# Setup phase: load order and semaphores of the relative-position bias chain in `load_weights`

A Trainium2 kernel in raw Bass, reviewed for correctness before it was run.

## The reference

~~~python
import numpy as np
import jax
import jax.numpy as jnp
def _softmax(x, axis=-1):
    return jax.nn.softmax(x, axis=axis)
def _gelu(x):
    return jax.nn.gelu(x, approximate=True)
def _silu(x):
    return jax.nn.silu(x)
def _sigmoid(x):
    return jax.nn.sigmoid(x)
def _layernorm(x, axis=-1, eps=1e-05):
    m = jnp.mean(x, axis=axis, keepdims=True)
    v = jnp.var(x, axis=axis, keepdims=True)
    return (x - m) / jnp.sqrt(v + eps)
def _scatter_add(tgt, idx, src, axis=0):
    return tgt.at[idx].add(src)
def _segment_sum(src, seg, n):
    return jax.ops.segment_sum(src, seg, n)
kernel_name = 'mk_seq_preln_d2_jaxref_r8_af146f'
def setup_inputs(seed: int=0):
    np.random.seed(seed)
    _w = jnp.asarray
    def _L0_attn_setup():
        import math
        import jax, jax.numpy as jnp
        import numpy as np
        NUM_BUCKETS = 32
        MAX_DISTANCE = 128
        HEADS = 16
        D_MODEL = 128
        SEQ = 128
        BATCH = 4
        SCALE = (D_MODEL // HEADS) ** (-0.5)
        def _rel_pos_bucket_causal(seq_len):
            pos = jnp.arange(seq_len)
            n = jnp.maximum(pos[:, None] - pos[None, :], 0)
            max_exact = NUM_BUCKETS // 2
            val_large = max_exact + (jnp.log(jnp.maximum(n, 1).astype(jnp.float32) / max_exact) / math.log(MAX_DISTANCE / max_exact) * (NUM_BUCKETS - max_exact)).astype(jnp.int32)
            val_large = jnp.minimum(val_large, NUM_BUCKETS - 1)
            return jnp.where(n < max_exact, n, val_large)
        key = jax.random.key(seed)
        ks = jax.random.split(key, 6)
        s = 0.02
        return {'x': jax.random.normal(ks[0], (BATCH, SEQ, D_MODEL), jnp.float32), 'Wq': jax.random.normal(ks[1], (D_MODEL, D_MODEL), jnp.float32) * s, 'bq': jnp.zeros((D_MODEL,), jnp.float32), 'Wk': jax.random.normal(ks[2], (D_MODEL, D_MODEL), jnp.float32) * s, 'bk': jnp.zeros((D_MODEL,), jnp.float32), 'Wv': jax.random.normal(ks[3], (D_MODEL, D_MODEL), jnp.float32) * s, 'bv': jnp.zeros((D_MODEL,), jnp.float32), 'Wo': jax.random.normal(ks[4], (D_MODEL, D_MODEL), jnp.float32) * s, 'bo': jnp.zeros((D_MODEL,), jnp.float32), 'rel_emb': jax.random.normal(ks[5], (NUM_BUCKETS, HEADS), jnp.float32) * s}
    _L0_attn_in = _L0_attn_setup()
    def _L0_ffn_setup():
        import jax, jax.numpy as jnp
        import numpy as np
        LATENT = 128
        LEAF_W = 64
        DEPTH = 4
        N_LEAVES = 2 ** DEPTH
        N_NODES = 2 ** DEPTH - 1
        B, S = (4, 256)
        def _fff_params(key, prefix):
            ks = jax.random.split(key, 4)
            d, h, l, n = (LATENT, LEAF_W, N_LEAVES, N_NODES)
            s_in = 1.0 / np.sqrt(d).astype(np.float32)
            s_h = 1.0 / np.sqrt(h).astype(np.float32)
            return {f'{prefix}_node_w': jax.random.normal(ks[0], (n, d), jnp.float32) * s_in, f'{prefix}_node_b': jax.random.normal(ks[1], (n,), jnp.float32) * s_in, f'{prefix}_w1': jax.random.normal(ks[2], (l, d, h), jnp.float32) * s_in, f'{prefix}_b1': jnp.zeros((l, h), jnp.float32), f'{prefix}_w2': jax.random.normal(ks[3], (l, h, d), jnp.float32) * s_h, f'{prefix}_b2': jnp.zeros((l, d), jnp.float32)}
        def _fff(x, node_w, node_b, w1, b1, w2, b2):
            Bx, Sx, D = x.shape
            xf = x.reshape(-1, D)
            N = xf.shape[0]
            cur = jnp.zeros((N,), jnp.int32)
            for _ in range(DEPTH):
                pw = node_w[cur]
                score = jnp.einsum('nd,nd->n', xf, pw) + node_b[cur]
                cur = 2 * cur + 1 + (score >= 0).astype(jnp.int32)
            leaf = cur - N_NODES
            sel = jax.nn.one_hot(leaf, N_LEAVES, dtype=xf.dtype)
            hidden_all = jax.nn.relu(jnp.einsum('nd,ldh->lnh', xf, w1) + b1[:, None, :])
            hidden = hidden_all * sel.T[:, :, None]
            out = jnp.einsum('lnh,lho->no', hidden, w2) + sel @ b2
            return out.reshape(Bx, Sx, D)
        key = jax.random.key(seed)
        kx, kq, kk, kv = jax.random.split(key, 4)
        inp = {'x': jax.random.normal(kx, (B, S, LATENT), jnp.float32)}
        inp.update(_fff_params(kq, 'q'))
        inp.update(_fff_params(kk, 'k'))
        inp.update(_fff_params(kv, 'v'))
        return inp
    _L0_ffn_in = _L0_ffn_setup()
    def _L1_attn_setup():
        import jax, jax.numpy as jnp
        import numpy as np
        import math
        DIM = 128
        HEADS = 16
        HEAD_DIM = DIM // HEADS
        B, N = (1, 512)
        key = jax.random.key(seed)
        k1, k2, k3, k4 = jax.random.split(key, 4)
        content = jax.random.normal(k1, (B, N, DIM), dtype=jnp.float32)
        Wq = jnp.eye(DIM, dtype=jnp.float32) + 0.02 * jax.random.normal(k2, (DIM, DIM), dtype=jnp.float32)
        Wk = jnp.eye(DIM, dtype=jnp.float32) + 0.02 * jax.random.normal(k3, (DIM, DIM), dtype=jnp.float32)
        Wv = jnp.eye(DIM, dtype=jnp.float32) + 0.02 * jax.random.normal(k4, (DIM, DIM), dtype=jnp.float32)
        return {'content': content, 'Wq': Wq, 'Wk': Wk, 'Wv': Wv}
    _L1_attn_in = _L1_attn_setup()
    def _L1_ffn_setup():
        import jax, jax.numpy as jnp
        import numpy as np
        DIM = 128
        def _reference_tuple_inner(x, W_r, W_k, W_v, mu_r, mu_k):
            B, T, C = x.shape
            x_prev = jnp.concatenate([jnp.zeros((B, 1, C), x.dtype), x[:, :-1, :]], axis=1)
            xr = mu_r * x + (1.0 - mu_r) * x_prev
            xk = mu_k * x + (1.0 - mu_k) * x_prev
            r = jax.nn.sigmoid(jnp.einsum('btc,dc->btd', xr, W_r))
            k = jnp.einsum('btc,dc->btd', xk, W_k)
            k_act = jnp.square(jax.nn.relu(k))
            out = r * jnp.einsum('btc,dc->btd', k_act, W_v)
            new_state = x[:, -1, :]
            return (out, new_state)
        key = jax.random.key(seed)
        ks = jax.random.split(key, 6)
        B, T, C = (8, 256, DIM)
        x = jax.random.normal(ks[0], (B, T, C), dtype=jnp.float32)
        s = 1.0 / np.sqrt(C)
        W_r = jax.random.uniform(ks[1], (C, C), jnp.float32, -s, s)
        W_k = jax.random.uniform(ks[2], (C, C), jnp.float32, -s, s)
        W_v = jax.random.uniform(ks[3], (C, C), jnp.float32, -s, s)
        mu_r = jax.random.uniform(ks[4], (C,), jnp.float32)
        mu_k = jax.random.uniform(ks[5], (C,), jnp.float32)
        return {'x': x, 'W_r': W_r, 'W_k': W_k, 'W_v': W_v, 'mu_r': mu_r, 'mu_k': mu_k}
    _L1_ffn_in = _L1_ffn_setup()
    _d = {'L0_attn_x': _L0_attn_in['x'], 'L0_attn_Wq': _L0_attn_in['Wq'], 'L0_attn_bq': _L0_attn_in['bq'], 'L0_attn_Wk': _L0_attn_in['Wk'], 'L0_attn_bk': _L0_attn_in['bk'], 'L0_attn_Wv': _L0_attn_in['Wv'], 'L0_attn_bv': _L0_attn_in['bv'], 'L0_attn_Wo': _L0_attn_in['Wo'], 'L0_attn_bo': _L0_attn_in['bo'], 'L0_attn_rel_emb': _L0_attn_in['rel_emb'], 'L0_ffn_q_node_w': _L0_ffn_in['q_node_w'], 'L0_ffn_q_node_b': _L0_ffn_in['q_node_b'], 'L0_ffn_q_w1': _L0_ffn_in['q_w1'], 'L0_ffn_q_b1': _L0_ffn_in['q_b1'], 'L0_ffn_q_w2': _L0_ffn_in['q_w2'], 'L0_ffn_q_b2': _L0_ffn_in['q_b2'], 'L0_ffn_k_node_w': _L0_ffn_in['k_node_w'], 'L0_ffn_k_node_b': _L0_ffn_in['k_node_b'], 'L0_ffn_k_w1': _L0_ffn_in['k_w1'], 'L0_ffn_k_b1': _L0_ffn_in['k_b1'], 'L0_ffn_k_w2': _L0_ffn_in['k_w2'], 'L0_ffn_k_b2': _L0_ffn_in['k_b2'], 'L0_ffn_v_node_w': _L0_ffn_in['v_node_w'], 'L0_ffn_v_node_b': _L0_ffn_in['v_node_b'], 'L0_ffn_v_w1': _L0_ffn_in['v_w1'], 'L0_ffn_v_b1': _L0_ffn_in['v_b1'], 'L0_ffn_v_w2': _L0_ffn_in['v_w2'], 'L0_ffn_v_b2': _L0_ffn_in['v_b2'], 'L1_attn_Wq': _L1_attn_in['Wq'], 'L1_attn_Wk': _L1_attn_in['Wk'], 'L1_attn_Wv': _L1_attn_in['Wv'], 'L1_ffn_W_r': _L1_ffn_in['W_r'], 'L1_ffn_W_k': _L1_ffn_in['W_k'], 'L1_ffn_W_v': _L1_ffn_in['W_v'], 'L1_ffn_mu_r': _L1_ffn_in['mu_r'], 'L1_ffn_mu_k': _L1_ffn_in['mu_k']}
    _x0 = _d['L0_attn_x']
    _d['L0_attn_x'] = jax.random.normal(jax.random.fold_in(jax.random.key(seed), 1), (4, 1024, 128), dtype=_x0.dtype)
    del _x0
    return _d
def reference(L0_attn_x, L0_attn_Wq, L0_attn_bq, L0_attn_Wk, L0_attn_bk, L0_attn_Wv, L0_attn_bv, L0_attn_Wo, L0_attn_bo, L0_attn_rel_emb, L0_ffn_q_node_w, L0_ffn_q_node_b, L0_ffn_q_w1, L0_ffn_q_b1, L0_ffn_q_w2, L0_ffn_q_b2, L0_ffn_k_node_w, L0_ffn_k_node_b, L0_ffn_k_w1, L0_ffn_k_b1, L0_ffn_k_w2, L0_ffn_k_b2, L0_ffn_v_node_w, L0_ffn_v_node_b, L0_ffn_v_w1, L0_ffn_v_b1, L0_ffn_v_w2, L0_ffn_v_b2, L1_attn_Wq, L1_attn_Wk, L1_attn_Wv, L1_ffn_W_r, L1_ffn_W_k, L1_ffn_W_v, L1_ffn_mu_r, L1_ffn_mu_k):
    def _L0_attn_ref(x, Wq, bq, Wk, bk, Wv, bv, Wo, bo, rel_emb):
        import math
        import jax, jax.numpy as jnp
        import numpy as np
        NUM_BUCKETS = 32
        MAX_DISTANCE = 128
        HEADS = 16
        D_MODEL = 128
        SEQ = 128
        BATCH = 4
        SCALE = (D_MODEL // HEADS) ** (-0.5)
        def _rel_pos_bucket_causal(seq_len):
            pos = jnp.arange(seq_len)
            n = jnp.maximum(pos[:, None] - pos[None, :], 0)
            max_exact = NUM_BUCKETS // 2
            val_large = max_exact + (jnp.log(jnp.maximum(n, 1).astype(jnp.float32) / max_exact) / math.log(MAX_DISTANCE / max_exact) * (NUM_BUCKETS - max_exact)).astype(jnp.int32)
            val_large = jnp.minimum(val_large, NUM_BUCKETS - 1)
            return jnp.where(n < max_exact, n, val_large)
        b, n, d = x.shape
        h, hd = (HEADS, d // HEADS)
        q = (x @ Wq.T + bq).reshape(b, n, h, hd).transpose(0, 2, 1, 3)
        k = (x @ Wk.T + bk).reshape(b, n, h, hd).transpose(0, 2, 1, 3)
        v = (x @ Wv.T + bv).reshape(b, n, h, hd).transpose(0, 2, 1, 3)
        sim = jnp.einsum('bhid,bhjd->bhij', q, k)
        rp_bucket = _rel_pos_bucket_causal(n)
        bias = rel_emb[rp_bucket]
        sim = sim + jnp.transpose(bias, (2, 0, 1)) * SCALE
        i = jnp.arange(n)
        causal = jnp.where(i[None, :] > i[:, None], -jnp.inf, 0.0).astype(sim.dtype)
        sim = sim + causal
        attn = jax.nn.softmax(sim, axis=-1)
        out = jnp.einsum('bhij,bhjd->bhid', attn, v)
        out = out.transpose(0, 2, 1, 3).reshape(b, n, d)
        return out @ Wo.T + bo
    def _L0_ffn_ref(x, q_node_w, q_node_b, q_w1, q_b1, q_w2, q_b2, k_node_w, k_node_b, k_w1, k_b1, k_w2, k_b2, v_node_w, v_node_b, v_w1, v_b1, v_w2, v_b2):
        import jax, jax.numpy as jnp
        import numpy as np
        LATENT = 128
        LEAF_W = 64
        DEPTH = 4
        N_LEAVES = 2 ** DEPTH
        N_NODES = 2 ** DEPTH - 1
        B, S = (4, 256)
        def _fff_params(key, prefix):
            ks = jax.random.split(key, 4)
            d, h, l, n = (LATENT, LEAF_W, N_LEAVES, N_NODES)
            s_in = 1.0 / np.sqrt(d).astype(np.float32)
            s_h = 1.0 / np.sqrt(h).astype(np.float32)
            return {f'{prefix}_node_w': jax.random.normal(ks[0], (n, d), jnp.float32) * s_in, f'{prefix}_node_b': jax.random.normal(ks[1], (n,), jnp.float32) * s_in, f'{prefix}_w1': jax.random.normal(ks[2], (l, d, h), jnp.float32) * s_in, f'{prefix}_b1': jnp.zeros((l, h), jnp.float32), f'{prefix}_w2': jax.random.normal(ks[3], (l, h, d), jnp.float32) * s_h, f'{prefix}_b2': jnp.zeros((l, d), jnp.float32)}
        def _fff(x, node_w, node_b, w1, b1, w2, b2):
            Bx, Sx, D = x.shape
            xf = x.reshape(-1, D)
            N = xf.shape[0]
            cur = jnp.zeros((N,), jnp.int32)
            for _ in range(DEPTH):
                pw = node_w[cur]
                score = jnp.einsum('nd,nd->n', xf, pw) + node_b[cur]
                cur = 2 * cur + 1 + (score >= 0).astype(jnp.int32)
            leaf = cur - N_NODES
            sel = jax.nn.one_hot(leaf, N_LEAVES, dtype=xf.dtype)
            hidden_all = jax.nn.relu(jnp.einsum('nd,ldh->lnh', xf, w1) + b1[:, None, :])
            hidden = hidden_all * sel.T[:, :, None]
            out = jnp.einsum('lnh,lho->no', hidden, w2) + sel @ b2
            return out.reshape(Bx, Sx, D)
        q = _fff(x, q_node_w, q_node_b, q_w1, q_b1, q_w2, q_b2)
        k = _fff(x, k_node_w, k_node_b, k_w1, k_b1, k_w2, k_b2)
        v = _fff(x, v_node_w, v_node_b, v_w1, v_b1, v_w2, v_b2)
        scale = 1.0 / np.sqrt(LATENT).astype(np.float32)
        attn = jax.nn.softmax(jnp.einsum('bqd,bkd->bqk', q, k) * scale, axis=-1)
        return jnp.einsum('bqk,bkd->bqd', attn, v)
    def _L1_attn_ref(content, Wq, Wk, Wv):
        import jax, jax.numpy as jnp
        import numpy as np
        import math
        DIM = 128
        HEADS = 16
        HEAD_DIM = DIM // HEADS
        B, N = (1, 512)
        b, n, d = content.shape
        Q = (content @ Wq).reshape(b, n, HEADS, HEAD_DIM)
        K = (content @ Wk).reshape(b, n, HEADS, HEAD_DIM)
        V = (content @ Wv).reshape(b, n, HEADS, HEAD_DIM)
        scores = jnp.einsum('bqhd,bkhd->bhqk', Q, K) / math.sqrt(HEAD_DIM)
        alpha = jax.nn.softmax(scores, axis=-1)
        causal = jnp.tril(jnp.ones((n, n), dtype=bool))
        alpha = jnp.where(causal, alpha, jnp.zeros((), dtype=alpha.dtype))
        Y = jnp.einsum('bhqk,bkhd->bqhd', alpha, V).reshape(b, n, d)
        return Y
    def _L1_ffn_ref(x, W_r, W_k, W_v, mu_r, mu_k):
        import jax, jax.numpy as jnp
        import numpy as np
        DIM = 128
        def _reference_tuple_inner(x, W_r, W_k, W_v, mu_r, mu_k):
            B, T, C = x.shape
            x_prev = jnp.concatenate([jnp.zeros((B, 1, C), x.dtype), x[:, :-1, :]], axis=1)
            xr = mu_r * x + (1.0 - mu_r) * x_prev
            xk = mu_k * x + (1.0 - mu_k) * x_prev
            r = jax.nn.sigmoid(jnp.einsum('btc,dc->btd', xr, W_r))
            k = jnp.einsum('btc,dc->btd', xk, W_k)
            k_act = jnp.square(jax.nn.relu(k))
            out = r * jnp.einsum('btc,dc->btd', k_act, W_v)
            new_state = x[:, -1, :]
            return (out, new_state)
        return _reference_tuple_inner(x, W_r, W_k, W_v, mu_r, mu_k)[0]
    x = L0_attn_x
    x = x + _L0_attn_ref(_layernorm(x, axis=-1), L0_attn_Wq, L0_attn_bq, L0_attn_Wk, L0_attn_bk, L0_attn_Wv, L0_attn_bv, L0_attn_Wo, L0_attn_bo, L0_attn_rel_emb)
    x = x + _L0_ffn_ref(_layernorm(x, axis=-1), L0_ffn_q_node_w, L0_ffn_q_node_b, L0_ffn_q_w1, L0_ffn_q_b1, L0_ffn_q_w2, L0_ffn_q_b2, L0_ffn_k_node_w, L0_ffn_k_node_b, L0_ffn_k_w1, L0_ffn_k_b1, L0_ffn_k_w2, L0_ffn_k_b2, L0_ffn_v_node_w, L0_ffn_v_node_b, L0_ffn_v_w1, L0_ffn_v_b1, L0_ffn_v_w2, L0_ffn_v_b2)
    x = x + _L1_attn_ref(_layernorm(x, axis=-1), L1_attn_Wq, L1_attn_Wk, L1_attn_Wv)
    x = x + _L1_ffn_ref(_layernorm(x, axis=-1), L1_ffn_W_r, L1_ffn_W_k, L1_ffn_W_v, L1_ffn_mu_r, L1_ffn_mu_k)
    return x
_drawn_inputs = setup_inputs
def setup_inputs(seed=0):
    import zlib
    import numpy as np
    out = dict(_drawn_inputs(seed))
    spreads = {'L0_attn_bq': (0.0, 0.8),
     'L0_attn_bk': (0.0, 0.8),
     'L0_attn_bv': (0.0, 0.1),
     'L0_attn_bo': (0.0, 0.1),
     'L0_ffn_q_b1': (0.0, 0.8),
     'L0_ffn_q_b2': (0.0, 0.8),
     'L0_ffn_k_b1': (0.0, 0.8),
     'L0_ffn_k_b2': (0.0, 0.8),
     'L0_ffn_v_b1': (0.0, 0.43),
     'L0_ffn_v_b2': (0.0, 0.1)}
    factors = {'L0_attn_Wq': 8.0,
     'L0_attn_Wk': 8.0,
     'L0_attn_Wv': 8.0,
     'L0_attn_rel_emb': 8.0,
     'L0_ffn_q_node_w': 4.807,
     'L0_ffn_q_node_b': 8.0,
     'L0_ffn_q_w1': 5.562,
     'L0_ffn_q_w2': 4.578,
     'L0_ffn_k_node_w': 4.636,
     'L0_ffn_k_node_b': 8.0,
     'L0_ffn_k_w1': 5.5,
     'L0_ffn_k_w2': 4.613,
     'L1_ffn_W_r': 4.015,
     'L1_ffn_mu_r': 8.0}
    for name, (base, spread) in spreads.items():
        noise = np.random.default_rng([zlib.crc32(name.encode()), seed]).standard_normal(out[name].shape)
        drawn = base * np.exp(spread * noise) if base else spread * noise
        out[name] = jnp.asarray(drawn.astype(out[name].dtype))
    for name, factor in factors.items():
        out[name] = (out[name] * factor).astype(out[name].dtype)
    return out
~~~

## The kernel before

This version passed the check below.

Parts that the change does not touch are left out, as marked.

~~~python
from contextlib import ExitStack
import concourse.bass as bass
from concourse import mybir
ALU = mybir.AluOpType
ACT = mybir.ActivationFunctionType
AXX = mybir.AxisListType.X
F32, F32R = mybir.dt.float32, mybir.dt.float32r
BF16 = mybir.dt.bfloat16
P = 128
B = 4
T = 1024
D = 128
HEADS = 16
HD = D // HEADS
NT = B * T // P
TPB = T // P
CH = 512
TPC = CH // P
CPB = T // CH
NCH = B * T // CH
EPS = 1e-5
PARTS = 3
SROWS = PARTS * PARTS * HD
MROW = 96
HSZ = PARTS * HD * T
BUCKETS = 32
MAX_DIST = 128
NEAR = 2 * P
ERW = 3 * P
NEG = -1.0e30
HEAD_SCALE = HD ** -0.5
LEAVES = 16
NODES = 15
DEPTH = 4
LW = 64
FF = 3
HID = LEAVES * LW // P
SELROW = 64
VW = 32
class Mem:
    def __init__(self, nc, ctx, tag):
        self.nc, self.ctx, self.tag = nc, ctx, tag
    def sb(self, name, shape, dt=F32):
        return self.ctx.enter_context(self.nc.sbuf_tensor(f"{self.tag}_{name}", shape, dt))
    def ps(self, name, shape, dt=F32):
        return self.ctx.enter_context(self.nc.psum_tensor(f"{self.tag}_{name}", shape, dt))
    def sem(self, name):
        return self.nc.alloc_semaphore(name=f"{self.tag}_{name}")
class Steps:
    def __init__(self, eng, sem, base=0):
        self.eng, self.sem, self.base, self.n = eng, sem, base, 0
    def did(self, ins):
        self.n += 1
        return ins.then_inc(self.sem, 1)
    def settle(self):
        self.eng.wait_ge(self.sem, self.base + self.n)
    def settle_alone(self, passed):
        wait_alone(self.eng, self.sem, self.base + self.n, passed)
def wait_alone(eng, sem, value, passed):
    eng.wait_ge(sem, value)
    eng.sem_inc(passed, 1)
def load_weights(nc, m, g, ins):
    wnat = m.sb("wnat", [P, 7, D])
    nodes_nat = m.sb("nodes_nat", [FF * NODES, D])
    rel = m.sb("rel", [BUCKETS, HEADS])
    onehot = m.sb("onehot", [BUCKETS, ERW])
    erow = m.sb("erow", [HEADS, ERW])
    identf = g["identf"]
    ebrev = m.sb("ebrev", [P, HEADS, NEAR])
    flip = m.sb("flip", [P, P])
    b2f = m.sb("b2f", [P, FF, D])
    b2d = m.sb("b2d", [P, FF, D])
    psW = m.ps("psW", [P, 8, D])
    psN = m.ps("psN", [P, 512])
    psE = m.ps("psE", [P, 512])
    psF = [m.ps(f"psF{i}", [P, CH]) for i in range(2)]
    flipped, flip_taken = m.sem("flipped"), m.sem("flip_taken")
    loaded_x, loaded_w, loaded_misc = m.sem("loaded_x"), m.sem("loaded_w"), m.sem("loaded_misc")
    loaded_b2 = m.sem("loaded_b2")
    made, zeroed = m.sem("made"), m.sem("zeroed")
    transposed, bias_ready, erow_ready = m.sem("transposed"), m.sem("bias_ready"), m.sem("erow_ready")
    erow_stored, eb_loaded = m.sem("erow_stored"), m.sem("eb_loaded")
    copied, split = m.sem("copied"), m.sem("split")
    squares = ["L0_attn_Wq", "L0_attn_Wk", "L0_attn_Wv", "L0_attn_Wo", "L1_ffn_W_r", "L1_ffn_W_k", "L1_ffn_W_v"]
    def bcast(name, parts=P):
        a = ins[name]
        n = 1
        for s in a.shape:
            n *= s
        return bass.AP(a.tensor, 0, [[0, parts], [1, n]])
    def column(name):
        return ins[name].rearrange("(d o) -> d o", o=1)
    W_N = len(squares) + FF
    with nc.Block() as block:
        @block.sync
        def _(sp):
            for i, name in enumerate(squares):
                sp.dma_start(wnat[:, i, :], ins[name]).then_inc(loaded_w, 16)
            for f, n in enumerate("qkv"):
                sp.dma_start(nodes_nat[f * NODES:(f + 1) * NODES, :], ins[f"L0_ffn_{n}_node_w"]).then_inc(loaded_w, 16)
            sp.dma_start(rel[:, :], ins["L0_attn_rel_emb"]).then_inc(loaded_misc, 16)
            sp.dma_start(onehot[:, :], ins["bucket_onehot"]).then_inc(loaded_misc, 16)
            x_t = ins["L0_attn_x"].rearrange("b (t p) d -> p (b t) d", p=P)
            for b in range(B):
                sp.dma_start(g["x"][:, b * TPB:(b + 1) * TPB, :], x_t[:, b * TPB:(b + 1) * TPB, :]).then_inc(loaded_x, 16)
            for i, name in enumerate(["L1_attn_Wq", "L1_attn_Wk", "L1_attn_Wv"]):
                sp.dma_start(g["w_c"][:, i, :], ins[name]).then_inc(loaded_x, 16)
            sp.wait_ge(loaded_w, 16 * W_N)
            sp.wait_ge(loaded_x, 16 * (B + 3))
            sp.wait_ge(erow_ready, 2)
            sp.dma_start(g["erow_dram"], erow[:, :]).then_inc(erow_stored, 16)
            sp.wait_ge(erow_stored, 16)
            sp.dma_start(ebrev[:, :, :], bass.AP(g["erow_dram"].tensor, 0, [[1, P], [ERW, HEADS], [1, NEAR]])).then_inc(eb_loaded, 16)
        @block.scalar
        def _(act):
            n = 0
            with nc.allow_non_contiguous_dma(reason="columns of biases, once"):
                for i, name in enumerate(["L0_attn_bq", "L0_attn_bk"]):
                    act.dma_start(g["bias_qk"][:, i:i + 1], column(name)).then_inc(loaded_misc, 16)
                for i, name in enumerate(["L1_ffn_mu_r", "L1_ffn_mu_k"]):
                    act.dma_start(g["mu"][:, i:i + 1], column(name)).then_inc(loaded_misc, 16)
                for f, nm in enumerate("qkv"):
                    act.dma_start(g["b1"][:, f, :], ins[f"L0_ffn_{nm}_b1"].rearrange("(m l) h -> (l h) m", l=2)).then_inc(loaded_misc, 16)
            act.dma_start(g["bv"][:, :], bcast("L0_attn_bv")).then_inc(loaded_misc, 16)
            act.dma_start(g["bo"][:, :], bcast("L0_attn_bo")).then_inc(loaded_misc, 16)
            for f, nm in enumerate("qkv"):
                act.dma_start(g["node_b"][:, f * NODES:(f + 1) * NODES], bcast(f"L0_ffn_{nm}_node_b")).then_inc(loaded_misc, 16)
                act.dma_start(g["w1"][:, f, :].rearrange("d (l h) -> d l h", l=LEAVES), ins[f"L0_ffn_{nm}_w1"].rearrange("l d h -> d l h")).then_inc(loaded_misc, 16)
                act.dma_start(g["w2"][:, f, :, :], ins[f"L0_ffn_{nm}_w2"].rearrange("(m l) h o -> (l h) m o", l=2)).then_inc(loaded_misc, 16)
            act.wait_ge(zeroed, 1)
            for f, nm in enumerate("qkv"):
                r = SELROW + f * LEAVES
                act.dma_start(b2f[r:r + LEAVES, f, :], ins[f"L0_ffn_{nm}_b2"]).then_inc(loaded_b2, 16)
            act.wait_ge(bias_ready, 1)
            act.activation(erow[:, :], psE[0:HEADS, 0:ERW], ACT.Exp, scale=HEAD_SCALE).then_inc(erow_ready, 1)
            act.wait_ge(transposed, 1)
            act.activation(g["w_a"][:, :, :], psW[:, 0:4, :], ACT.Copy).then_inc(copied, 1)
            act.activation(g["w_d"][:, :, :], psW[:, 4:7, :], ACT.Copy).then_inc(copied, 1)
            act.activation(g["node_wT"][:, :], psN[:, 0:FF * NODES], ACT.Copy).then_inc(copied, 1)
            act.wait_ge(copied, 3)
            for i in range(HEADS // 2):
                act.wait_ge(flipped, i + 1)
                act.activation(g["ebias"][:, 2 * i:2 * i + 2, :].rearrange("p h q -> p (h q)"), psF[i % 2][:, :], ACT.Copy).then_inc(flip_taken, 1)
            act.wait_ge(flip_taken, HEADS // 2)
            act.wait_ge(loaded_misc, 16 * (2 + 7 + 2 + 3 * FF))
        @block.gpsimd
        def _(pool):
            st = Steps(pool, made)
            st.did(pool.memset(identf[:, :], 0.0))
            st.did(pool.memset(g["identb"][:, :], 0.0))
            st.did(pool.memset(flip[:, :], 0.0))
            st.did(pool.memset(g["tri"][:, :], 1.0))
            st.did(pool.memset(g["maskneg"][:, :], 0.0))
            st.did(pool.memset(g["masknegT"][:, :], 0.0))
            st.did(pool.memset(g["leafx"][:, :], -NEG))
            st.settle()
            for t in (identf, g["identb"]):
                st.did(pool.affine_select(out=t[:, :], in_=t[:, :], compare_op=ALU.not_equal, fill=1.0, base=0,
                                          pattern=[[-1, P]], channel_multiplier=1))
            st.did(pool.affine_select(out=flip[:, :], in_=flip[:, :], compare_op=ALU.not_equal, fill=1.0, base=1 - P,
                                      pattern=[[1, P]], channel_multiplier=1))
            st.did(pool.affine_select(out=g["tri"][:, :], in_=g["tri"][:, :], compare_op=ALU.is_ge, fill=0.0, base=0,
                                      pattern=[[1, NEAR]], channel_multiplier=-1))
            st.did(pool.affine_select(out=g["maskneg"][:, :], in_=g["maskneg"][:, :], compare_op=ALU.is_ge, fill=NEG, base=0,
                                      pattern=[[-1, P]], channel_multiplier=1))
            st.did(pool.affine_select(out=g["masknegT"][:, :], in_=g["masknegT"][:, :], compare_op=ALU.is_ge, fill=NEG, base=0,
                                      pattern=[[1, P]], channel_multiplier=-1))
            st.did(pool.affine_select(out=g["leafx"][:, :], in_=g["leafx"][:, :], compare_op=ALU.is_ge, fill=0.0, base=0,
                                      pattern=[[1, FF * LEAVES * LW]], channel_multiplier=-LW))
            st.settle()
            st.did(pool.affine_select(out=g["leafx"][:, :], in_=g["leafx"][:, :], compare_op=ALU.is_ge, fill=0.0, base=LW - 1,
                                      pattern=[[-1, FF * LEAVES * LW]], channel_multiplier=LW))
            st.settle()
        @block.vector
        def _(dve):
            dve.memset(b2f[:, :, :], 0.0).then_inc(zeroed, 1)
            st = Steps(dve, split)
            st.did(dve.memset(g["selT"][:, :], 0.0))
            dve.wait_ge(erow_ready, 1)
            dve.memset(erow[:, 0:P - 1], 0.0).then_inc(erow_ready, 1)
            dve.wait_ge(loaded_b2, 16 * FF)
            dve.wait_ge(zeroed, 1)
            for i in range(PARTS):
                src = b2f if i == 0 else b2d
                st.did(dve.tensor_copy(g["b2p"][:, i, :, :], src[:, :, :]))
                st.settle()
                if i < PARTS - 1:
                    st.did(dve.tensor_tensor(b2d[:, :, :], src[:, :, :], g["b2p"][:, i, :, :], ALU.subtract))
                    st.settle()
        @block.tensor
        def _(pe):
            pe.wait_ge(loaded_misc, 16 * (2 + 7 + 2 + 3 * FF))
            pe.matmul(psE[0:HEADS, 0:ERW], rel[:, :], onehot[:, :], start=True, stop=True).then_inc(bias_ready, 1)
            pe.wait_ge(made, 10)
            pe.wait_ge(loaded_w, 16 * W_N)
            for i in range(7):
                pe.transpose(psW[:, i, :], wnat[:, i, :], identf[:, :])
            pe.transpose(psN[:, 0:FF * NODES], nodes_nat[:, :], identf[0:FF * NODES, 0:FF * NODES]).then_inc(transposed, 1)
            pe.wait_ge(eb_loaded, 16)
            for i in range(HEADS // 2):
                if i >= 2:
                    pe.wait_ge(flip_taken, i - 1)
                pe.matmul(psF[i % 2][:, :], flip[:, :], ebrev[:, 2 * i:2 * i + 2, :].rearrange("p h q -> p (h q)"), start=True, stop=True).then_inc(flipped, 1)
def pipeline(eng, stages, count=NCH):
    most = max(lag for _, lag in stages)
    start = most + 2 + most % 2
    def step(n, u, static):
        for stage, lag in stages:
            if not static:
                stage(n - lag, (u - lag) % 2, False)
            elif 0 <= n - lag < count:
                stage(n - lag, (u - lag) % 2, n - lag < 2)
    for n in range(start):
        step(n, n % 2, True)
    if start < count:
        with eng.Fori(start // 2, count // 2) as pair:
            for u in range(2):
                step(pair * 2 + u, u, False)
    for n in range(count, count + most):
        step(n, n % 2, True)
class Norm:
    STATS, SCALE = TPC + TPC, 4
    def __init__(self, m, x):
        self.x = x
        self.stats, self.mv = m.sb("stats", [P, 2, TPC, 6]), m.sb("mv", [P, 2, TPC, 2])
        self.var, self.root = m.sb("var", [P, 2, TPC]), m.sb("root", [P, 2, TPC])
        self.newton, self.xn = m.sb("newton", [P, 2, 2, TPC]), m.sb("xn", [P, 2, TPC, D])
        self.stat_steps, self.scale_steps = m.sem("stat_steps"), m.sem("scale_steps")
        self.var_ready, self.root_ready, self.xn_ready = m.sem("var_ready"), m.sem("root_ready"), m.sem("xn_ready")
        self.passed = m.sem("passed")
    def statistics(self, dve, c, u):
        st = Steps(dve, self.stat_steps, c * self.STATS)
        for t in range(TPC):
            st.did(dve.bn_stats(self.stats[:, u, t, :], self.x[:, c * TPC + t, :]))
        st.settle_alone(self.passed)
        for t in range(TPC):
            st.did(dve.bn_aggr(self.mv[:, u, t, :], self.stats[:, u, t, :]))
        st.settle()
        dve.tensor_scalar(self.var[:, u, :], self.mv[:, u, :, 1], EPS, None, ALU.add).then_inc(self.var_ready, 1)
    def take_root(self, act, c, u):
        act.wait_ge(self.var_ready, c + 1)
        act.activation(self.root[:, u, :], self.var[:, u, :], ACT.Sqrt).then_inc(self.root_ready, 1)
    def scale(self, dve, c, u, transposed, early):
        st = Steps(dve, self.scale_steps, c * self.SCALE)
        r, t = self.newton[:, u, 0, :], self.newton[:, u, 1, :]
        dve.wait_ge(self.root_ready, c + 1)
        st.did(dve.reciprocal(r, self.root[:, u, :]))
        st.settle()
        st.did(dve.scalar_tensor_tensor(t, r, -0.5, r, ALU.mult, ALU.mult))
        st.settle()
        st.did(dve.tensor_tensor(t, t, self.var[:, u, :], ALU.mult))
        st.settle()
        st.did(dve.scalar_tensor_tensor(r, t, 1.5, r, ALU.add, ALU.mult))
        st.settle()
        if not early:
            dve.wait_ge(transposed, c - 1)
        for t in range(TPC):
            last = dve.tensor_scalar(self.xn[:, u, t, :], self.x[:, c * TPC + t, :], self.mv[:, u, t, 0:1],
                                     self.newton[:, u, 0, t:t + 1], ALU.subtract, ALU.mult)
        last.then_inc(self.xn_ready, 1)
def project_heads(nc, m, g, w, biased):
    norm = Norm(m, g["x"])
    xnT = m.sb("xnT", [P, 2, CH])
    qk = m.sb("qk", [P, 2, 2, CH])
    rest = m.sb("rest", [P, 2, 2, CH])
    parts = [m.sb(f"parts{u}", [P, 2, PARTS, CH], BF16) for u in range(2)]
    psT = [m.ps(f"psT{u}", [P, CH]) for u in range(2)]
    psQK = [m.ps(f"psQK{u}", [P, 2, CH]) for u in range(2)]
    psV = [m.ps(f"psV{u}", [P, TPC, D]) for u in range(2)]
    transposed, xnT_ready = m.sem("transposed"), m.sem("xnT_ready")
    qkv_done, qk_ready, v_taken = m.sem("qkv_done"), m.sem("qk_ready"), m.sem("v_taken")
    hi_ready, rest_ready, mid_ready, lo_ready = m.sem("hi_ready"), m.sem("rest_ready"), m.sem("mid_ready"), m.sem("lo_ready")
    passed = m.sem("passed_split")
    stored = [m.sem(f"stored{u}") for u in range(2)]
    STORES = 2 * PARTS
    with nc.Block() as block:
        @block.vector
        def _(dve):
            def statistics(c, u, early):
                norm.statistics(dve, c, u)
            def scale(c, u, early):
                norm.scale(dve, c, u, transposed, early)
            def values(c, u, early):
                dve.wait_ge(qkv_done, c + 1)
                v_all = g["v_all"][:, :, :, :].rearrange("p h (c t) e -> p h c t e", t=TPC)
                for t in range(TPC):
                    vout = v_all[:, :, c, t, :]
                    vin = psV[u][:, t, :].rearrange("p (h e) -> p h e", h=HEADS)
                    if biased:
                        last = dve.tensor_tensor(vout, vin, g["bv"][:, :].rearrange("p (h e) -> p h e", h=HEADS), ALU.add)
                    else:
                        last = dve.tensor_copy(vout, vin)
                last.then_inc(v_taken, 1)
            def lows(c, u, early):
                dve.wait_ge(mid_ready, c + 1)
                dve.tensor_tensor(parts[u][:, :, 2, :], rest[:, u], parts[u][:, :, 1, :], ALU.subtract).then_inc(lo_ready, 1)
            pipeline(dve, [(scale, 1), (statistics, 0), (values, 3), (lows, 4)])
        @block.gpsimd
        def _(pool):
# ... lines 300 to 304 left out
        def _(act):
# ... lines 306 to 312 left out
            def highs(c, u, early):
# ... lines 314 to 316 left out
                for i in range(2):
                    if biased:
                        ins = act.activation(qk[:, u, i, :], psQK[u][:, i, :], ACT.Identity, bias=g["bias_qk"][:, i:i + 1])
                    else:
                        ins = act.activation(qk[:, u, i, :], psQK[u][:, i, :], ACT.Copy, scale=HEAD_SCALE if i == 0 else 1.0)
                ins.then_inc(qk_ready, 1)
                act.wait_ge(qk_ready, c + 1)
                if not early:
# ... lines 325 to 329 left out
            pipeline(act, [(turned, 1), (root, 0), (highs, 3), (mids, 4)])
        @block.tensor
        def _(pe):
            def turn(c, u, early):
# ... lines 334 to 351 left out
        def _(sp):
            def store(part, ready):
                def run(c, u, early):
                    sp.wait_ge(ready, c + 1)
                    at = (c - u) * (HSZ // 2) + u * CH
                    q = bass.AP(g["q_dram"].tensor, at + part * HD * T, [[B * HSZ, HEADS], [T, HD], [1, CH]])
                    sp.dma_start(q, parts[u][:, 0, part, :]).then_inc(stored[u], 16)
                    k = bass.AP(g["k_dram"].tensor, at + part * T, [[B * HSZ, HEADS], [PARTS * T, HD], [1, CH]])
                    sp.dma_start(k, parts[u][:, 1, part, :]).then_inc(stored[u], 16)
                return run
# ... lines 362 to 364 left out
def attend_heads(nc, m, g, causal):
    SUMMED = TPB // 2
    ORDER = list(range(TPB)) if causal else [4, 5, 6, 3, 0, 1, 2, 7]
    def sums_before(k):
        return sum(qb < SUMMED for qb in ORDER[:k])
    NG = HEADS * B
    LAG = 3
    ROWS_AT = LAG
    halves = [[h for h in range(2) if (h + 1) * CH > kb * P] for kb in range(TPB)]
    first_unit = [sum(len(x) for x in halves[:kb]) for kb in range(TPB + 1)]
    UNITS = first_unit[-1]
    NS = 3
# ... lines 377 to 380 left out
    def near(kb):
        return kb * P, min(T, kb * P + (NEAR if causal else P))
    qS = [m.sb(f"qS{u}", [P, T], BF16) for u in range(B)]
    kS = [m.sb(f"kS{u}", [P, T], BF16) for u in range(B)]
# ... lines 385 to 390 left out
    NMP = 2 if causal else 3
# ... lines 392 to 425 left out
    with nc.Block() as block:
        @block.sync
        def _(sp):
            def load_s(n, u):
                q = bass.AP(g["q_dram"].tensor, n * HSZ, [[T, PARTS * HD], [0, PARTS], [1, T]])
                sp.dma_start(qS[u][0:SROWS, :], q).then_inc(s_loaded[u], 16)
                k = bass.AP(g["k_dram"].tensor, n * HSZ, [[0, PARTS], [T, HD * PARTS], [1, T]])
                sp.dma_start(kS[u][0:SROWS, :], k).then_inc(s_loaded[u], 16)
            def load_r(n, u):
# ... lines 435 to 451 left out
            def store_at(n):
                return bass.AP(g["o_dram"].tensor, n * (VW * T), [[2 * P, 4], [T, VW], [1, 2 * P]])
            program(sp, step)
            sp.wait_ge(o_taken, NG)
# ... lines 456 to 488 left out
        def _(pool):
# ... lines 490 to 502 left out
            def stage_v(n, p):
                src = g["v_all"][:, :, :, :].rearrange("p h (b t) e -> p (h b) t e", b=B)[:, n, :, :]
                ins = pool.tensor_copy(v_ones[p][:, :, 0:HD], src)
                if not causal:
                    ins = pool.tensor_copy(v_only[p][:, :, 0:HD], src)
                ins.then_inc(v_staged, 1)
            def minus_maxima(n, p, static):
                st = Steps(pool, nm_steps, n * 3)
# ... lines 511 to 552 left out
        def _(act):
# ... lines 554 to 560 left out
            def sum_later(n, k, p, static):
# ... lines 562 to 568 left out
                if k == 0 and (static is None or static >= 2):
                    act.wait_ge(later_kept, n - 1)
                act.activation(unused[:, before % 2, 0:T - a], psM[k % 2][:, a:T], ACT.Exp, bias=mx[:, p, qb:qb + 1],
                               accum_out=later[:, p, qb:qb + 1]).then_inc(later_done, 1)
            act.wait_ge(pool_ready, 1)
# ... lines 574 to 585 left out
            def step(n, u, known):
                p = u % 2
                for kb in range(TPB):
                    for i, h in enumerate(halves[kb]):
# ... lines 590 to 592 left out
                        if kb == 0 and i == 0 and (known is None or known >= 2):
                            act.wait_ge(pv_done, n - 1)
                        act.activation(probs[p][:, kb, a:z], psS[unit % NS][:, a - h * CH:z - h * CH], ACT.Exp).then_inc(exp_done, 1)
                        if i > 0:
                            continue
# ... lines 598 to 606 left out
            take_o(NG - 1, 1, NG - 1)
        @block.tensor
        def _(pe):
            def max_scores(n, u, k, static):
# ... lines 611 to 713 left out
class Gather:
# ... lines 715 to 733 left out
    def load(self, sp):
        g, o, r = self.g, self.g["o_dram"].tensor, self.g["r_dram"].tensor
        half = T // 2
        sp.dma_start(self.den[:, :], bass.AP(o, HD * T, [[VW * T, HEADS * B], [half, 2], [1, half]])).then_inc(self.den_loaded, 16)
        for b in range(2):
            self.load_num(sp, b)
        sp.wait_ge(self.rden_ready, 1)
        sp.dma_start(bass.AP(r, 0, [[half, P], [1, half]]), self.rden[:, :]).then_inc(self.rden_stored, 16)
        sp.wait_ge(self.rden_stored, 16)
        for b in range(B):
            if b >= 2:
                sp.wait_ge(self.att_ready, (b - 1) * CPB)
                self.load_num(sp, b)
            sp.dma_start(self.inv[b % 2][:, :], bass.AP(r, b * T, [[B * T, HEADS], [0, HD], [1, T]])).then_inc(self.loaded[b], 16)
    def load_num(self, sp, b):
        o = self.g["o_dram"].tensor
        sp.dma_start(self.num[b % 2][:, :], bass.AP(o, b * (VW * T), [[B * VW * T, HEADS], [T, HD], [1, T]])).then_inc(self.loaded[b], 16)
def add_projected(nc, m, g):
    norm, gather = Norm(m, g["x"]), Gather(nc, m, g)
    att = m.sb("att", [P, 2, TPC, P])
    xnT_now = m.sb("xnT_now", [P, 2, CH])
    NN = FF * NODES
    score = m.sb("score", [P, TPC, NN])
    bits = m.sb("bits", [P, TPC, NN])
    nbits = m.sb("nbits", [P, TPC, NN])
    way = [m.sb(f"way{i}", [P, TPC, FF, 2 ** (i + 1)]) for i in range(DEPTH - 1)]
    sel = m.sb("sel", [P, 2, TPC, P])
    psY = [m.ps(f"psY{u}", [P, TPC, D]) for u in range(2)]
# ... lines 762 to 768 left out
    ROUTE = 3 + DEPTH
    with nc.Block() as block:
# ... lines 771 to 774 left out
        def _(pool):
# ... lines 776 to 789 left out
            AHEAD = 4
# ... lines 791 to 801 left out
        def _(dve):
            dve.memset(sel[:, :, :, :], 0.0).then_inc(cleared, 1)
            gather.reciprocals(dve)
            def add(c, u, early):
                xs = g["x"][:, bass.ds(c * TPC, TPC), :]
                dve.wait_ge(bias_added, c + 1)
                dve.wait_ge(projected, c + 1)
                dve.tensor_tensor(xs, psY[u][:, :, :], xs, ALU.add).then_inc(added, 1)
                wait_alone(dve, added, c + 1, norm.passed)
                norm.statistics(dve, c, u)
            def scale(c, u, early):
                norm.scale(dve, c, u, transposed, early)
            def route(c, u, early):
                st = Steps(dve, route_steps, c * ROUTE)
# ... lines 816 to 823 left out
                for d in range(DEPTH):
                    lo, w = 2 ** d - 1, 2 ** d
                    for tree in range(FF):
                        if d < DEPTH - 1:
                            out = way[d][:, :, tree, :].rearrange("p t (n s) -> p t n s", s=2)
# ... lines 829 to 839 left out
                assert st.n == ROUTE
                dve.tensor_scalar(sel[:, u, :, 0:FF * LEAVES], sel[:, u, :, SELROW:SELROW + FF * LEAVES], -1.0, None, ALU.add).then_inc(sel_ready, 1)
            pipeline(dve, [(scale, 2), (add, 1), (route, 3)])
        @block.scalar
        def _(act):
            def root(c, u, early):
                norm.take_root(act, c, u)
            def turned(c, u, early):
# ... lines 848 to 851 left out
                act.activation(xnT_now[:, u, :], psT[u][:, :], ACT.Copy).then_inc(xnT_ready, 1)
                act.activation(g["x_hi"][:, bass.ds(c * CH, CH)], psT[u][:, :], ACT.Copy).then_inc(xnT_ready, 1)
            def selected(c, u, early):
                act.wait_ge(sel_turned, c + 1)
                act.activation(g["selT"][:, bass.ds(c * CH, CH)], psL[:, :], ACT.Copy).then_inc(sel_taken, 1)
            pipeline(act, [(turned, 2), (root, 1), (selected, 4)])
        @block.tensor
        def _(pe):
            def project(c, u, early):
# ... lines 861 to 888 left out
def trees(nc, m, g):
    NH = 4
# ... lines 891 to 895 left out
    NP = 4
# ... lines 897 to 900 left out
    lo_ready = m.sem("lo_ready")
    w_hi = [[m.sem(f"w_hi{f}{k}") for k in range(2)] for f in range(FF)]
    w_lo = [[m.sem(f"w_lo{f}{k}") for k in range(2)] for f in range(FF)]
    v_turned, v_taken = m.sem("v_turned"), m.sem("v_taken")
    used = m.sem("used")
    LAG = 2
# ... lines 907 to 912 left out
    with nc.Block() as block:
        def rounds(eng, body, start=None):
            for f in range(FF):
                if start:
                    start(f)
# ... lines 918 to 924 left out
        def _(pool):
            split_weights(pool, 0, 1)
            for f in range(1, FF):
                if f >= 2:
                    pool.wait_ge(used, (f - 1) * NCH * HID)
                for k in range(2):
                    split_weights(pool, f, k)
        @block.tensor
        def _(pe):
            def start(f):
                for k in range(2):
                    pe.wait_ge(w_lo[f][k], 1)
            def body(f, b, u, first):
                c = b * CPB + u + f * NCH
                toks = bass.ds(b * T + u * CH, CH)
                (w1_hi, w1_lo), (w2_hi, w2_lo) = wp[f % 2]
                for i in range(HID + LAG):
# ... lines 942 to 954 left out
                    if i >= LAG:
# ... lines 956 to 963 left out
                        pe.matmul(psO[u][:, :], w2_hi[:, rows], hid_lo[j % NH][:, :], start=False, stop=j == HID - 1).then_inc(used, 1)
                if f == FF - 1:
                    pe.wait_ge(out_taken, c + 1)
                    pe.wait_ge(v_taken, b * CPB + u + 1)
# ... lines 968 to 986 left out
        def _(dve):
# ... lines 988 to 998 left out
            def outputs(f, b, u):
                c = b * CPB + u + f * NCH
                dve.wait_ge(used, (c + 1) * HID)
                if f < FF - 1:
                    dve.tensor_copy(g["qkT"][:, f, bass.ds(b * T + u * CH, CH)], psO[u][:, :]).then_inc(out_taken, 1)
                else:
                    dve.tensor_copy(vT[:, :], psO[u][:, :]).then_inc(out_taken, 1)
                    dve.wait_ge(v_turned, b * CPB + u + 1)
                    dve.tensor_copy(g["v_tok"][:, bass.ds(b * TPB + u * TPC, TPC), :], psV[:, :].rearrange("p (t d) -> p t d", t=TPC)).then_inc(v_taken, 1)
            rounds(dve, body)
def attend_wide(nc, m, g):
    SC = float(D) ** -0.5
# ... lines 1011 to 1024 left out
    with nc.Block() as block:
        @block.tensor
        def _(pe):
            def score(b, qb, first):
# ... lines 1029 to 1033 left out
                for h in range(2):
                    last = pe.matmul(psS[qb % 2][:, h * CH:(h + 1) * CH], qs[:, qb * P:(qb + 1) * P],
                                     g["qkT"][:, 1, bass.ds(b * T + h * CH, CH)], start=True, stop=True)
                last.then_inc(scored, 1)
            def turn(b, qb, first):
# ... lines 1039 to 1068 left out
        def _(pool):
            def body(b, first):
                if not first:
                    pool.wait_ge(scored, b * TPB)
                pool.tensor_copy(qs[:, :], g["qkT"][:, 0, bass.ds(b * T, T)]).then_inc(q_staged, 1)
            batches(pool, body)
        @block.vector
# ... lines 1076 to 1109 left out
        def _(act):
            def body(b, first):
                def exponentials(qb):
# ... lines 1113 to 1115 left out
                    if not first or qb >= 2:
                        act.wait_ge(flipped, 2 * n - 2)
                        act.wait_ge(rden_ready, n - 1)
                    act.activation(probs[p][:, :], psS[p][:, :], ACT.Exp, bias=nmx[:, p:p + 1], scale=SC,
                                   accum_out=den[:, p:p + 1]).then_inc(exp_done, 1)
                exponentials(0)
# ... lines 1122 to 1130 left out
def finish_layers(nc, m, g, out):
# ... lines 1132 to 1153 left out
    with nc.Block() as block:
        @block.sync
        def _(sp):
            gather.load(sp)
            for c in range(NCH):
                sp.wait_ge(out_ready, c + 1)
                dst = bass.AP(out.tensor, c * (CH * D), [[D, P], [P * D, TPC], [1, D]])
                sp.dma_start(dst, res[:, c % 2, :, :]).then_inc(out_stored[c % 2], 16)
            for u in range(2):
# ... lines 1163 to 1190 left out
        def _(dve):
# ... lines 1192 to 1225 left out
            for n in range(NCH + 5):
# ... lines 1227 to 1232 left out
                if 0 <= n - 2 < NCH:
                    norm.scale(dve, n - 2, n % 2, transposed, n - 2 < 2)
                if 0 <= n - 1 < NCH:
                    add(n - 1, (n - 1) % 2)
        @block.scalar
        def _(act):
# ... lines 1239 to 1246 left out
            def earlier(c, u, early):
# ... lines 1248 to 1250 left out
                for i in range(2):
                    last = act.activation(prev[:, u, i, :], xT[u][:, 0:CH], ACT.Copy, scale=omm[:, i:i + 1])
                last.then_inc(prev_ready, 1)
            def gates(c, u, early):
# ... lines 1255 to 1262 left out
            pipeline(act, [(earlier, 3), (gates, 4), (turned, 2), (root, 1)])
        @block.tensor
        def _(pe):
            later = g["later"][:, :, :, :].rearrange("p n t o -> p (n t o)").rearrange("p (r s) -> p s r", s=TPC)
# ... lines 1267 to 1301 left out
def build(nc, ins, out, phases=99):
    ctx = ExitStack()
    with ctx:
        gm = Mem(nc, ctx, "g")
        g = {
            "x": gm.sb("x", [P, NT, D]),
            "identf": gm.sb("identf", [P, P]), "identb": gm.sb("identb", [P, P], BF16),
            "w_a": gm.sb("w_a", [P, 4, D]), "w_c": gm.sb("w_c", [P, 3, D]), "w_d": gm.sb("w_d", [P, 3, D]),
            "node_wT": gm.sb("node_wT", [P, FF * NODES]), "node_b": gm.sb("node_b", [P, FF * NODES]),
            "bias_qk": gm.sb("bias_qk", [P, 2]), "bv": gm.sb("bv", [P, D]), "bo": gm.sb("bo", [P, D]),
            "mu": gm.sb("mu", [P, 2]), "b1": gm.sb("b1", [P, FF, HID]),
            "tri": gm.sb("tri", [P, NEAR]), "maskneg": gm.sb("maskneg", [P, P], BF16),
            "masknegT": gm.sb("masknegT", [P, P], BF16),
            "q_dram": nc.dram_tensor("q_parts", [HEADS, B, PARTS, HD, T], BF16, kind="Internal").ap(),
            "k_dram": nc.dram_tensor("k_parts", [HEADS, B, HD, PARTS, T], BF16, kind="Internal").ap(),
            "o_dram": nc.dram_tensor("head_outputs", [HEADS, B, VW, T], F32, kind="Internal").ap(),
            "r_dram": nc.dram_tensor("reciprocals", [HEADS, B, T], F32, kind="Internal").ap(),
            "erow_dram": nc.dram_tensor("bias_rows", [HEADS, ERW], F32, kind="Internal").ap(),
        }
        def phase(tag, f, *args):
            with nc.cleanup_on_exit(), ExitStack() as own:
                f(nc, Mem(nc, own, tag), g, *args)
        g["w1"], g["w2"] = gm.sb("w1", [P, FF, LEAVES * LW]), gm.sb("w2", [P, FF, HID, D])
        g["b2p"] = gm.sb("b2p", [P, PARTS, FF, D], BF16)
        g["leafx"] = gm.sb("leafx", [P, FF * LEAVES * LW], BF16)
        g["selT"] = gm.sb("selT", [P, B * T], BF16)
        with ExitStack() as one:
            m1 = Mem(nc, one, "one")
            g["ebias"] = m1.sb("ebias", [P, HEADS, NEAR])
            g["v_all"] = m1.sb("v_all", [P, HEADS, B * TPB, HD])
            phase("setup", load_weights, ins)
            phase("proj1", project_heads, g["w_a"], True)
            phase("heads1", attend_heads, True)
# ... lines 1335 to 1343 left out
        with ExitStack() as three:
# ... lines 1345 to 1349 left out
            phase("finish", finish_layers, out)
def bucket_onehot():
    import numpy as np
    n = np.arange(P + NEAR) - (P - 1)
    near = np.maximum(n, 0)
    exact = BUCKETS // 2
# ... lines 1356 to 1361 left out
_INS = ['L0_attn_x', 'L0_attn_Wq', 'L0_attn_bq', 'L0_attn_Wk', 'L0_attn_bk', 'L0_attn_Wv', 'L0_attn_bv', 'L0_attn_Wo',
        'L0_attn_bo', 'L0_attn_rel_emb', 'L0_ffn_q_node_w', 'L0_ffn_q_node_b', 'L0_ffn_q_w1', 'L0_ffn_q_b1',
        'L0_ffn_q_w2', 'L0_ffn_q_b2', 'L0_ffn_k_node_w', 'L0_ffn_k_node_b', 'L0_ffn_k_w1', 'L0_ffn_k_b1',
        'L0_ffn_k_w2', 'L0_ffn_k_b2', 'L0_ffn_v_node_w', 'L0_ffn_v_node_b', 'L0_ffn_v_w1', 'L0_ffn_v_b1',
        'L0_ffn_v_w2', 'L0_ffn_v_b2', 'L1_attn_Wq', 'L1_attn_Wk', 'L1_attn_Wv', 'L1_ffn_W_r', 'L1_ffn_W_k',
        'L1_ffn_W_v', 'L1_ffn_mu_r', 'L1_ffn_mu_k']
def kernel(**inputs):
# ... lines 1369 to 1372 left out
    nc = _bacc.Bacc("TRN2", target_bir_lowering=False, num_devices=1)
    arrays, ins = {}, {}
    for name in [*_INS, "bucket_onehot"]:
        a = bucket_onehot() if name == "bucket_onehot" else _np.ascontiguousarray(inputs[name])
        arrays[f"in_{name}"] = a
        ins[name] = nc.dram_tensor(f"in_{name}", a.shape, _mybir.dt.from_np(a.dtype), kind="ExternalInput").ap()
    out = nc.dram_tensor("out_x", (B, T, D), F32, kind="ExternalOutput").ap()
    build(nc, ins, out)
    r = _run(nc, [arrays], core_ids=[0])
    return r.results[0]["out_x"]
~~~

## The change

The relative-position bias passes through a long chain: a one-hot matmul, an exponential, a store to DRAM, a skewed reload and a flip by matmul. The change starts that chain first. `rel` and `onehot` are loaded ahead of everything else on a semaphore of their own, the exponential becomes ScalarE's first work, and the row store and skewed reload are placed around the `x` and `w_c` loads. The remaining weight and bias loads then overlap the chain instead of preceding it.

~~~diff
--- before.py
+++ after.py
@@ -75,9 +75,9 @@
     psE = m.ps("psE", [P, 512])
     psF = [m.ps(f"psF{i}", [P, CH]) for i in range(2)]
     flipped, flip_taken = m.sem("flipped"), m.sem("flip_taken")
     loaded_x, loaded_w, loaded_misc = m.sem("loaded_x"), m.sem("loaded_w"), m.sem("loaded_misc")
-    loaded_b2 = m.sem("loaded_b2")
+    loaded_b2, loaded_rel = m.sem("loaded_b2"), m.sem("loaded_rel")
     made, zeroed = m.sem("made"), m.sem("zeroed")
     transposed, bias_ready, erow_ready = m.sem("transposed"), m.sem("bias_ready"), m.sem("erow_ready")
     erow_stored, eb_loaded = m.sem("erow_stored"), m.sem("eb_loaded")
     copied, split = m.sem("copied"), m.sem("split")
@@ -93,28 +93,29 @@
     W_N = len(squares) + FF
     with nc.Block() as block:
         @block.sync
         def _(sp):
+            sp.dma_start(rel[:, :], ins["L0_attn_rel_emb"]).then_inc(loaded_rel, 16)
+            sp.dma_start(onehot[:, :], ins["bucket_onehot"]).then_inc(loaded_rel, 16)
             for i, name in enumerate(squares):
                 sp.dma_start(wnat[:, i, :], ins[name]).then_inc(loaded_w, 16)
             for f, n in enumerate("qkv"):
                 sp.dma_start(nodes_nat[f * NODES:(f + 1) * NODES, :], ins[f"L0_ffn_{n}_node_w"]).then_inc(loaded_w, 16)
-            sp.dma_start(rel[:, :], ins["L0_attn_rel_emb"]).then_inc(loaded_misc, 16)
-            sp.dma_start(onehot[:, :], ins["bucket_onehot"]).then_inc(loaded_misc, 16)
+            sp.wait_ge(erow_ready, 2)
+            sp.dma_start(g["erow_dram"], erow[:, :]).then_inc(erow_stored, 16)
             x_t = ins["L0_attn_x"].rearrange("b (t p) d -> p (b t) d", p=P)
             for b in range(B):
                 sp.dma_start(g["x"][:, b * TPB:(b + 1) * TPB, :], x_t[:, b * TPB:(b + 1) * TPB, :]).then_inc(loaded_x, 16)
             for i, name in enumerate(["L1_attn_Wq", "L1_attn_Wk", "L1_attn_Wv"]):
                 sp.dma_start(g["w_c"][:, i, :], ins[name]).then_inc(loaded_x, 16)
+            sp.wait_ge(erow_stored, 16)
+            sp.dma_start(ebrev[:, :, :], bass.AP(g["erow_dram"].tensor, 0, [[1, P], [ERW, HEADS], [1, NEAR]])).then_inc(eb_loaded, 16)
             sp.wait_ge(loaded_w, 16 * W_N)
             sp.wait_ge(loaded_x, 16 * (B + 3))
-            sp.wait_ge(erow_ready, 2)
-            sp.dma_start(g["erow_dram"], erow[:, :]).then_inc(erow_stored, 16)
-            sp.wait_ge(erow_stored, 16)
-            sp.dma_start(ebrev[:, :, :], bass.AP(g["erow_dram"].tensor, 0, [[1, P], [ERW, HEADS], [1, NEAR]])).then_inc(eb_loaded, 16)
         @block.scalar
         def _(act):
-            n = 0
+            act.wait_ge(bias_ready, 1)
+            act.activation(erow[:, :], psE[0:HEADS, 0:ERW], ACT.Exp, scale=HEAD_SCALE).then_inc(erow_ready, 1)
             with nc.allow_non_contiguous_dma(reason="columns of biases, once"):
                 for i, name in enumerate(["L0_attn_bq", "L0_attn_bk"]):
                     act.dma_start(g["bias_qk"][:, i:i + 1], column(name)).then_inc(loaded_misc, 16)
                 for i, name in enumerate(["L1_ffn_mu_r", "L1_ffn_mu_k"]):
@@ -130,10 +131,8 @@
             act.wait_ge(zeroed, 1)
             for f, nm in enumerate("qkv"):
                 r = SELROW + f * LEAVES
                 act.dma_start(b2f[r:r + LEAVES, f, :], ins[f"L0_ffn_{nm}_b2"]).then_inc(loaded_b2, 16)
-            act.wait_ge(bias_ready, 1)
-            act.activation(erow[:, :], psE[0:HEADS, 0:ERW], ACT.Exp, scale=HEAD_SCALE).then_inc(erow_ready, 1)
             act.wait_ge(transposed, 1)
             act.activation(g["w_a"][:, :, :], psW[:, 0:4, :], ACT.Copy).then_inc(copied, 1)
             act.activation(g["w_d"][:, :, :], psW[:, 4:7, :], ACT.Copy).then_inc(copied, 1)
             act.activation(g["node_wT"][:, :], psN[:, 0:FF * NODES], ACT.Copy).then_inc(copied, 1)
@@ -141,9 +140,9 @@
             for i in range(HEADS // 2):
                 act.wait_ge(flipped, i + 1)
                 act.activation(g["ebias"][:, 2 * i:2 * i + 2, :].rearrange("p h q -> p (h q)"), psF[i % 2][:, :], ACT.Copy).then_inc(flip_taken, 1)
             act.wait_ge(flip_taken, HEADS // 2)
-            act.wait_ge(loaded_misc, 16 * (2 + 7 + 2 + 3 * FF))
+            act.wait_ge(loaded_misc, 16 * (7 + 2 + 3 * FF))
         @block.gpsimd
         def _(pool):
             st = Steps(pool, made)
             st.did(pool.memset(identf[:, :], 0.0))
@@ -188,9 +187,9 @@
                     st.did(dve.tensor_tensor(b2d[:, :, :], src[:, :, :], g["b2p"][:, i, :, :], ALU.subtract))
                     st.settle()
         @block.tensor
         def _(pe):
-            pe.wait_ge(loaded_misc, 16 * (2 + 7 + 2 + 3 * FF))
+            pe.wait_ge(loaded_rel, 32)
             pe.matmul(psE[0:HEADS, 0:ERW], rel[:, :], onehot[:, :], start=True, stop=True).then_inc(bias_ready, 1)
             pe.wait_ge(made, 10)
             pe.wait_ge(loaded_w, 16 * W_N)
             for i in range(7):
~~~

## The check

The check is the build for the chip, then a run in the instruction-level simulator with its race detector on. The run must end, and the outputs must be finite and agree with the reference within bounds. The ways it can end:

A. it passes
B. a data race: two accesses to the same memory (SBUF, PSUM or DRAM) that nothing orders, a PSUM bank conflict among them
C. a semaphore race: a wait that different increments can meet, or an increment or clear that is not ordered with a wait and can change what the wait sees
D. deadlock or hang: instructions wait on each other for ever, whether the build finds the cycle, the simulator stops, or the run times out
E. NaN or inf turns up in an output or on the way
F. wrong values: finite, but they differ from the reference by more than the check allows
G. a read of memory that was never written or still holds another tile's data, or an access out of bounds
H. the build refuses the kernel: no space, an operand or instruction that the hardware rules do not allow, or a check of the builder such as low-precision accumulation
I. the chip stops the program with an error

## The review, before the run

The change touches only `load_weights`, so the risks are a cyclic wait, a stale semaphore total, or a consumer that lost its ordering.

**Deadlock, the place of least trust.** SP now blocks on `sp.wait_ge(erow_ready, 2)` before it issues the `x` and `w_c` loads, and ACT blocks on `bias_ready` before it issues any DMA. Traced in order:
- SP issues `rel`, `onehot`, seven squares and three node loads with no wait in front.
- PE needs only `loaded_rel` at 32, and two loads of 16 give 32. It then runs the `psE` matmul and raises `bias_ready`.
- ACT runs the Exp and brings `erow_ready` to 1.
- DVE reaches `dve.wait_ge(erow_ready, 1)` after two memsets that wait on nothing, clears the prefix and brings it to 2. SP proceeds.

No link in this chain needs `x`, `loaded_misc`, `loaded_b2` or `transposed`. DVE's wait for `loaded_b2` comes after its `erow` memset. ACT's b2 loads wait for `zeroed`, which is DVE's first instruction. PE's later `eb_loaded` wait needs only SP's `ebrev` load, which needs only `erow_stored`. There is no cycle.

**Counts.**
- `loaded_misc` keeps 2 `bias_qk`, 2 `mu`, 3 `b1`, `bv`, `bo` and 9 tree loads. That is 18, and ACT waits for 16 * (7 + 2 + 9) = 288, the full total.
- `loaded_w` is 10 loads against `W_N` = 10.
- `loaded_x` is 7 loads against B + 3 = 7.
- `loaded_b2` is 3 loads against 48.
- Every DMA wait takes the full total, so no partial completion can satisfy one.
- `erow_ready` gets 1 from ACT and then 1 from DVE, which itself waits for the first. Neither wait is ambiguous.

**`rel` and `onehot`.** Their only reader is the PE matmul, behind the 32. PE no longer waits for `loaded_misc`, but none of its other operands come from those loads. `wnat` and `nodes_nat` are behind `loaded_w`, `identf` and `flip` are behind `made` at 10, and `ebrev` is behind `eb_loaded`.

**`erow` and its DRAM copy.** ACT writes the whole tile, DVE overwrites columns 0 to 126 after the first increment, and SP stores at 2. The reload follows `sp.wait_ge(erow_stored, 16)`. Its largest offset within a row is 127 + 255 = 382, below `ERW` = 384. The `loaded_w` and `loaded_x` waits that used to precede the store protected nothing in it.

**End of phase.** SP still waits for `loaded_w` and `loaded_x`, ACT for `loaded_misc`, and PE for `loaded_rel` and `eb_loaded`. Later phases already depended on the end of the block to pass on such waits: `x` was waited for only by SP before the change too. Cleanup finds no increment outstanding.

**PSUM.** `psW` takes two banks, `psN` and `psE` one each, and `psF` two: six of eight. ACT reads `psE` while PE may write `psW`, which is a different bank.

**Names, build and numerics.** The removed `n = 0` has no use in the scalar block. One added semaphore in a phase with about fifteen is no pressure. Exp has the same operands and scale as before, and only its place in the queue moves. ACT gained no dependence on GpSimd's constants beyond what it had. Shapes, dtypes and arithmetic are unchanged.

Chances: A 95%, B 1%, C 1%, D 1%, E 0.3%, F 0.5%, G 0.5%, H 0.5%, I 0.2%.
Forecast: A.

## The result

The version passed the check.

## Which parts matter

Each of these was run through the same check:

- the change without its part at lines 97 to 97 (from `for i, name in enumerate(squares):`) of the kernel before: deadlocked ("DeadlockException: Deadlock detected! / simulate(): machine quiescent with 11 timeline(s) still parked — deadlock: /   core 0 I-159: parked on SemWait { wait: SyncWait { sync_type: semaphore, id: 111, ant_name: Some("setup_erow_ready"), wait_mode: sem_ge_imm, wait_value: Some(1), wait_reg: None }, receive_overhead_ns: 7 }")
- the change without its part at lines 101 to 102 (from `sp.dma_start(rel[:, :], ins["L0_attn_rel_emb"]).then_inc(loaded_misc, `) of the kernel before: failed with a data race ("RaceCondition: Single-core race (core 0) / WRITE(setup_rel) without proper synchronization with prior op READ(setup_rel) which is PE instruction #1, but this WRITE is only synchronized with PE instructions through #0. The current op is SDMA packets on HWDGE queue of SP (qSPDynamicHW) engines 0,1,2,3,4,5,6,7,8,9,10,11,12,13,14,15 (#12 on engine 0). / Prior Instruction I-177 :  PE Matmult wait:S[setup_loaded_rel]>=32 out=[dt.float32@setup_psE_set:[[512, 16], [1, 384]]] in=[dt.float32@setup_onehot_set:[[384, 32], [1, 384]], dt.float32@setup_rel_set:[[16, 32")
- the change without its part at lines 108 to 116 (from `sp.wait_ge(loaded_w, 16 * W_N)`) of the kernel before: deadlocked ("DeadlockException: Deadlock detected! / simulate(): machine quiescent with 46 timeline(s) still parked — deadlock: /   core 0 I-109: parked on SemWait { wait: SyncWait { sync_type: semaphore, id: 100, ant_name: Some("setup_flipped"), wait_mode: sem_ge_imm, wait_value: Some(1), wait_reg: None }, receive_overhead_ns: 8 }")

## Why

The change is one reordering spread over SP, ACT and PE, and it holds because the chain moved to the front needs nothing that now stands behind it.

**The new blocking points.**
- In SP's code, the `rel` and `onehot` loads come first, then seven squares and three node loads. Only then comes `sp.wait_ge(erow_ready, 2)`.
- PE's first instruction waits for those two loads: `pe.wait_ge(loaded_rel, 32)`, and 2 × 16 = 32.
- ACT's first instruction, `act.wait_ge(bias_ready, 1)`, waits for PE's matmul. The Exp then raises `erow_ready` to 1.
- DVE has only two memsets ahead of `dve.wait_ge(erow_ready, 1)`. Its memset of `erow[:, 0:P - 1]` gives the second increment, and SP goes on.

Every DMA that one of SP's waits depends on is issued by SP ahead of that wait, so SP's waits close no cycle.

**What the partial runs decide.** Each leaves a half-made change.
- Without the early loads, `rel` and `onehot` are not loaded at all, since the old loads are also gone. PE's wait for `loaded_rel` is its first instruction and nothing raises that semaphore. The matmul and the Exp behind it do not run. The reported wait for `setup_erow_ready` at 1 can only be DVE's, because SP waits for 2.
- Without the part at lines 101 to 102, `rel` is loaded a second time on the old lines. SP has no wait on PE between the two loads, so the second write races with the matmul's read. The detector names exactly that pair. That version also lacks the only remaining store of `erow`, a further fault the run did not reach.
- Without the part at lines 108 to 116, the old tail of SP returns, but the Exp is missing: its new place is left out and its old place is deleted. PE finishes its transposes and then waits for `eb_loaded`. SP, earlier in its own list, waits for `erow_ready` at 2, which can no longer be reached: the Exp's increment is gone, and DVE's stands behind DVE's own wait for 1. ACT passes its copies and parks at `act.wait_ge(flipped, i + 1)` with i = 0, which is the reported wait for `setup_flipped` at 1.

**Slips close by, not run.** Keeping PE's old first wait would have closed a cycle. ACT issues the `loaded_misc` loads only after `bias_ready`, while PE would wait for `loaded_misc` before the matmul that raises `bias_ready`. Keeping the old total in ACT's last wait would have hung too. The remaining loads are 7 + 2 + 9 = 18, giving 288, while the old total is 16 × 20 = 320.

**The pass through DRAM.** The reload reads what the store wrote. Other loads now stand between them, but `sp.wait_ge(erow_stored, 16)` still precedes the `ebrev` load. The Trainium skill, page "DMA: Bandwidth & Descriptors", says that sharing a queue does not order two such DMAs and that the full completion count does. Dropping this wait would leave the reload unordered; not run.

**Consumers that lost a wait.** PE no longer waits for `loaded_misc`. Its operands in this phase are covered by `loaded_rel`, `made`, `loaded_w` and `eb_loaded`. Later readers of `bias_qk`, `bv` and the tree weights rely on ACT's final wait and the end of the block. `x` already relied in the same way on SP's wait alone.

**Not settled.** The runs do not test SP's wait placement alone, or the edited totals alone. Nothing shown tells whether the phase became faster.

## On a chip

No chip run is shown, so any time saved by starting the bias chain first is open. The store and reload through DRAM depend on a wait for the full completion count, which the Trainium skill's DMA page gives as sufficient and the code keeps in `sp.wait_ge(erow_stored, 16)`. The Exp has the same operands as before the change, so nothing shown suggests a new numerical risk there.

## The review in hindsight

The forecast was right. The deciding step was walking the chain from SP's unblocked loads through PE, ACT and DVE and stating that "No link in this chain needs `x`, `loaded_misc`, `loaded_b2` or `transposed`." That closed the riskiest place, SP's new wait in front of the `x` loads. Two of the partial runs deadlocked when a link of that same chain was missing, so the place was well chosen.

The recount of `loaded_misc` to 18 loads and 288 closed the other likely hang. It also looked at what PE lost by no longer waiting for `loaded_misc`, and listed the semaphore that covers each remaining operand. It did not spell out that PE's changed wait was necessary, because ACT now issues the `loaded_misc` loads only after `bias_ready`; saying so would have shown why the edits must come together.

## What to carry to other kernels

When a dependency chain is moved earlier across several engine queues, list for each new blocking wait what its producers need, and confirm that none of it stands, in any queue, behind that wait or behind something that depends on that wait. Check that each moved instruction exists exactly once: the partial runs show that a missing producer deadlocks and that a load issued twice can race with its reader. When loads move to another semaphore, recount both totals in every wait on them. Keep the wait for the full completion count between a DMA store and the DMA that reads it back, whatever else is placed between them.
